# A change to a kernel

A Trainium2 kernel in Tile for eight cores. Each change is traced through the code before it is run; then its result is given, and at the end why.

## The inputs

From the reference program:

~~~python
kernel_name = 'mk_seq_postln_d1_jaxref_r8_444841'
~~~

The reference program's inputs, by name, type and shape, before any split over the cores:

~~~text
L0_attn_x: bfloat16 [4, 1024, 128]
L0_attn_log_A_diag: bfloat16 [128, 16]
L0_attn_B_w: bfloat16 [16, 128]
L0_attn_C_w: bfloat16 [128, 16]
L0_attn_D_vec: bfloat16 [128]
L0_ffn_ln1_w: bfloat16 [128]
L0_ffn_ln1_b: bfloat16 [128]
L0_ffn_ln2_w: bfloat16 [128]
L0_ffn_ln2_b: bfloat16 [128]
L0_ffn_conv_w: bfloat16 [128, 1, 3]
L0_ffn_attn_w: bfloat16 [128, 384]
L0_ffn_proj_w: bfloat16 [128, 128]
L0_ffn_router_w: bfloat16 [128, 4]
L0_ffn_expert_wv: bfloat16 [4, 128, 1024]
L0_ffn_expert_proj: bfloat16 [4, 512, 128]
~~~

## The kernel

This version passes the check below.

~~~python
import numpy as np
import concourse.bass as bass
import concourse.tile as tile
from concourse import mybir
F32 = mybir.dt.float32
BF = mybir.dt.bfloat16
ALU = mybir.AluOpType
ACTF = mybir.ActivationFunctionType
AX = mybir.AxisListType
EPS = 1e-5
FULL = 31.9
S8 = float(1.0 / np.sqrt(8.0))
def input_shard_spec():
    return {"L0_attn_x": (("core_a", "core_b"), None, None)}
def _tables():
    p = np.arange(128)
    ident = np.eye(128, dtype=np.float32)
    l = np.arange(8)
    j = p // 16
    negpow = np.where(l[None] >= j[:, None], -(l[None] - j[:, None]), -1e30).astype(np.float32)
    wscale = -(7 - j)[:, None].astype(np.float32)
    d16 = (p[:, None] % 16 == np.arange(16)[None]).astype(np.float32)
    negl = -np.broadcast_to(l[None] + 1.0, (128, 8)).astype(np.float32)
    d8 = (p[:, None] // 16 == np.arange(8)[None]).astype(np.float32)
    cst = np.concatenate([negpow, wscale, d16, negl, d8], 1).astype(np.float32)
    inv = 1.0 / 10000.0 ** (np.arange(0, 8, 2, dtype=np.float64) / 8)
    inv = np.concatenate([inv, inv])
    def rope(t):
        fr = t[..., None] * inv
        return [np.cos(fr).reshape(128, -1), np.sin(fr).reshape(128, -1)]
    ck = rope(p[:, None] + 128 * np.arange(8)[None])
    u = np.arange(64)
    dyn = []
    for par in (0, 1):
        msk = np.where(p[:, None] <= 2 * u[None] + par, 3e38, 0.0)
        dyn.append(np.concatenate([msk] + rope(256 * np.arange(4)[None] + 2 * p[:, None] + par) + ck, 1))
    return cst, np.stack(dyn).reshape(256, -1).astype(np.float32)
def body(tc, ins, outs, dbg=None):
    nc = tc.nc
    cst_np, dyn_np = _tables()
    V, A, G, T, S = nc.vector, nc.scalar, nc.gpsimd, nc.tensor, nc.sync
    x_in = ins["L0_attn_x"]
    out = outs[0]
    pid = nc.partition_id()
    par = pid % 2
    with (
        tc.tile_pool(name="cst", bufs=1) as cp,
        tc.tile_pool(name="work", bufs=2) as wp,
        tc.tile_pool(name="pt", bufs=6) as ppool,
        tc.tile_pool(name="big", bufs=2, space=bass.MemoryType.PSUM) as bigp,
        tc.tile_pool(name="acc", bufs=1, space=bass.MemoryType.PSUM) as accp,
        tc.tile_pool(name="mid", bufs=3, space=bass.MemoryType.PSUM) as midp,
    ):
        def sb(name, shape, dt=F32):
            return cp.tile(shape, dt, name=name)
        def big(name):
            return bigp.tile([128, 1024], F32, name=name, tag="big")
        def mid(name, dt=F32):
            return midp.tile([128, 512 if dt == F32 else 1024], dt, name=name, tag="mid")
        sched = tc.manual_schedule()
        sched.__enter__()
        dma = lambda q, dst, src: q.dma_start(out=dst, in_=src)
        xt = sb("xt", [128, 1024], BF)
        lA = sb("lA", [128, 16], BF)
        Cw = sb("Cw", [128, 16], BF)
        rows = sb("rows", [48, 128], BF)
        rows2 = sb("rows2", [3, 128], BF)
        cst = sb("cst", [128, cst_np.shape[1]])
        convw = sb("convw", [128, 3], BF)
        wqkv = sb("wqkv", [128, 384], BF)
        dyn = sb("dyn", [128, dyn_np.shape[1]])
        projw = sb("projw", [128, 128], BF)
        rtw = sb("rtw", [128, 4], BF)
        ln2wb = sb("ln2wb", [128, 256], BF)
        wv = sb("wv", [128, 4, 1024], BF)
        ep = sb("ep", [128, 4, 4, 128], BF)
        dyn_d = nc.inline_tensor(dyn_np, name="dyn_t")
        fold16 = lambda t: t.flatten().rearrange("(g r) -> g r", g=16)
        dma(S, xt[:], x_in[0].rearrange("(c l) d -> c (l d)", l=8))
        dma(A, lA[:], ins["L0_attn_log_A_diag"][:, :])
        dma(S, rows[0:16, :], ins["L0_attn_B_w"][:, :])
        dma(A, cst[:], nc.inline_tensor(cst_np, name="cst_t")[:, :])
        dma(S, rows[16:32, :], fold16(ins["L0_attn_log_A_diag"][:, :]))
        dma(S, rows[32:48, :], fold16(ins["L0_attn_C_w"][:, :]))
        dma(A, Cw[:], ins["L0_attn_C_w"][:, :])
        dma(S, rows2[0:1, :], ins["L0_attn_D_vec"][:].unsqueeze(0))
        dma(S, rows2[1:2, :], ins["L0_ffn_ln1_w"][:].unsqueeze(0))
        dma(S, rows2[2:3, :], ins["L0_ffn_ln1_b"][:].unsqueeze(0))
        dma(S, convw[:], ins["L0_ffn_conv_w"][:, 0, :])
        dma(S, wqkv[:], ins["L0_ffn_attn_w"][:, :])
        dma(S, dyn[:], dyn_d[bass.ds(par * 128, 128), :])
        dma(S, projw[:], ins["L0_ffn_proj_w"][:, :])
        dma(S, rtw[:], ins["L0_ffn_router_w"][:, :])
        dma(S, ln2wb[:, 0:128], ins["L0_ffn_ln2_w"][:].partition_broadcast(128))
        dma(S, ln2wb[:, 128:256], ins["L0_ffn_ln2_b"][:].partition_broadcast(128))
        dma(S, wv[:], ins["L0_ffn_expert_wv"][:, :, :].rearrange("e c f -> c e f"))
        for e in range(4):
            dma(S, ep[:, :, e, :], ins["L0_ffn_expert_proj"][e].rearrange("(t f) c -> f t c", t=4))
        o = [0]
        def take(n):
            r = cst[:, o[0]:o[0] + n]
            o[0] += n
            return r
        negpow, wscale, d16, negl, d8 = take(8), take(1), take(16), take(8), take(8)
        ident_t = sb("ident", [128, 128])
        ident = ident_t[:]
        G.memset(ident, 0.0)
        G.affine_select(out=ident, in_=ident, compare_op=ALU.not_equal, fill=1.0, base=0, pattern=[[-1, 128]], channel_multiplier=1)
        identb = sb("identb", [128, 128], BF)
        warm = sb("warm", [128, 512], BF)
        V.memset(warm[:], 0.0)
        Zb = sb("Zb", [128, 240], BF)
        V.memset(Zb[:], 0.0)
        Bz = sb("Bz", [128, 129])
        V.memset(Bz[:, 0:1], 0.0)
        dec = sb("dec", [128, 16, 128])
        V.memset(dec[:, :, 0:1], 0.0)
        hT = sb("hT", [128, 1026])
        V.memset(hT[:, 0:2], 0.0)
        Vst = sb("Vst", [128, 8, 16, 32], BF)
        V.memset(Vst[:, :, :, 16:32], 1.0)
        V.tensor_copy(out=identb[:], in_=ident)
        epsc = sb("epsc", [128, 2])
        G.memset(epsc[:, 0:1], -0.5)
        heat = accp.tile([128, 512], F32, name="heat", tag="O")
        def warmup(n, w=512):
            for _ in range(n):
                T.matmul(heat[:, 0:w], warm[:, 0:128], warm[:, 0:w], start=True, stop=True)
        warmup(5)
        rep = sb("rep", [128, 2, 8, 16], BF)
        V.tensor_copy(out=rep[:, 0], in_=lA[:].unsqueeze(1).to_broadcast([128, 8, 16]))
        G.tensor_copy(out=rep[:, 1], in_=Cw[:].unsqueeze(1).to_broadcast([128, 8, 16]))
        XT = sb("XT", [128, 8, 128], BF)
        ec_ps = mid("ec_ps", BF)
        xTv = [big("xT%d" % h)[:, 0:512].bitcast(BF) for h in range(2)]
        def xt_half(h):
            for l in range(4):
                T.transpose(xTv[h][:, l * 128:(l + 1) * 128], xt[:, (4 * h + l) * 128:(4 * h + l + 1) * 128], identb[:])
            V.tensor_copy(out=XT[:, 4 * h:4 * h + 4].rearrange("p a b -> p (a b)"), in_=xTv[h][:, 0:512])
        xt_half(0)
        warmup(1, 128)
        T.transpose(ec_ps[:, 0:128], rep[:, 0].rearrange("p a b -> p (a b)"), identb[:])
        xt_half(1)
        warmup(1, 256)
        pt_ps = mid("pt_ps", BF)
        T.transpose(pt_ps[:, 0:48], rows[:], identb[0:48, 0:48])
        ET = sb("ET", [128, 128])
        A.activation(ET[:], ec_ps[:, 0:128], ACTF.Exp)
        Gf = sb("Gf", [128, 128])
        A.activation(Gf[:], ET[:], ACTF.Exp, scale=wscale)
        W = sb("W", [128, 128, 16])
        def make_w(q):
            V.tensor_tensor(out=W[:, 32 * q:32 * q + 32], in0=Gf[:, 32 * q:32 * q + 32].unsqueeze(2).to_broadcast([128, 32, 16]),
                            in1=d16.unsqueeze(1).to_broadcast([128, 32, 16]), op=ALU.mult)
        V.tensor_copy(out=Zb[:, 112:128], in_=pt_ps[:, 0:16])
        make_w(0)
        P32 = sb("P32", [128, 32])
        A.copy(out=P32[:], in_=pt_ps[:, 16:48])
        E2 = sb("E2", [128, 16])
        A.activation(E2[:], P32[:, 0:16], ACTF.Exp)
        C2 = P32[:, 16:32]
        A8 = sb("A8", [128, 16])
        A.activation(A8[:], E2[:], ACTF.Exp, scale=-8.0)
        bt_ps = mid("bt_ps")
        warmup(1, 256)
        for j in range(8):
            T.matmul(bt_ps[:, 0:128], Zb[:, 112 - 16 * j:240 - 16 * j], XT[:, j], start=(j == 0), stop=(j == 7))
        warmup(1)
        def make_dec(q):
            A.copy(out=dec[:, 4 * q:4 * q + 4, 1:128], in_=A8[:, 4 * q:4 * q + 4].unsqueeze(2).to_broadcast([128, 4, 127]))
        A.copy(out=Bz[:, 1:129], in_=bt_ps[:, 0:128])
        Bt, Bs = Bz[:, 1:129], Bz[:, 0:128]
        make_dec(0)
        make_w(1)
        make_w(2)
        make_w(3)
        T.transpose(ec_ps[:, 128:256], rep[:, 1].rearrange("p a b -> p (a b)"), identb[:])
        T.transpose(pt_ps[:, 64:67], rows2[:], identb[0:3, 0:3])
        P3 = sb("P3", [128, 3])
        A.copy(out=P3[:], in_=pt_ps[:, 64:67])
        lw1, lb1 = P3[:, 1:2], P3[:, 2:3]
        CT = sb("CT", [128, 128])
        A.copy(out=CT[:], in_=ec_ps[:, 128:256])
        a2 = sb("a2", [128, 16, 8])
        G.tensor_tensor(out=a2[:], in0=E2[:].unsqueeze(2).to_broadcast([128, 16, 8]),
                        in1=negl.unsqueeze(1).to_broadcast([128, 16, 8]), op=ALU.mult)
        D1 = sb("D1", [128, 1])
        G.tensor_scalar(out=D1[:], in0=P3[:, 0:1], scalar1=1.0, scalar2=None, op0=ALU.add)
        dgf = sb("dgf", [128, 128])
        G.tensor_scalar(out=dgf[:], in0=ident, scalar1=D1[:], scalar2=None, op0=ALU.mult)
        dg = sb("dg", [128, 2, 128], BF)
        G.tensor_copy(out=dg[:, 0], in_=dgf[:])
        G.tensor_sub(out=dg[:, 1], in0=dgf[:], in1=dg[:, 0])
        A.activation(a2[:], a2[:], ACTF.Exp)
        G.tensor_tensor(out=a2[:], in0=a2[:], in1=C2.unsqueeze(2).to_broadcast([128, 16, 8]), op=ALU.mult)
        CA = sb("CA", [128, 16, 8, 8])
        def make_ca(h):
            G.tensor_tensor(out=CA[:, 8 * h:8 * h + 8].rearrange("p g l d -> p (g l) d"),
                            in0=a2[:, 8 * h:8 * h + 8].rearrange("p g l -> p (g l)").unsqueeze(2).to_broadcast([128, 64, 8]),
                            in1=d8.unsqueeze(1).to_broadcast([128, 64, 8]), op=ALU.mult)
        M = sb("M", [128, 8, 128])
        def make_m(l0):
            for l in range(l0, l0 + 4):
                A.activation(M[:, l], ET[:], ACTF.Exp, scale=negpow[:, l:l + 1])
            G.tensor_tensor(out=M[:, l0:l0 + 4], in0=M[:, l0:l0 + 4], in1=CT[:].unsqueeze(1).to_broadcast([128, 4, 128]), op=ALU.mult)
        make_dec(1)
        make_m(0)
        make_dec(2)
        make_ca(0)
        make_m(4)
        make_dec(3)
        make_ca(1)
        hc = sb("hc", [128, 1024])
        hcb = sb("hcb", [128, 2, 1024], BF)
        hcq = sb("hcq", [128, 4, 2, 128], BF)
        wkv = sb("wkv", [128, 384], BF)
        wq = sb("wq", [128, 256], BF)
        wq4 = wqkv[:].rearrange("d (k h t f) -> d k h t f", k=3, h=16, t=2)
        G.tensor_copy(out=wkv[:, 0:128], in_=wqkv[:, 128:256])
        G.tensor_copy(out=wkv[:, 256:384], in_=wqkv[:, 256:384])
        G.tensor_copy(out=wq[:, 0:128], in_=wqkv[:, 0:128])
        for k, dst in ((0, wq[:, 128:256]), (1, wkv[:, 128:256])):
            dv = dst.rearrange("d (h t f) -> d h t f", h=16, t=2)
            G.tensor_scalar(out=dv[:, :, 0, :], in0=wq4[:, k, :, 1, :], scalar1=-1.0, scalar2=None, op0=ALU.mult)
            G.tensor_copy(out=dv[:, :, 1, :], in_=wq4[:, k, :, 0, :])
        Kst = sb("Kst", [128, 4, 1024], BF)
        Qst = sb("Qst", [128, 4, 512], BF)
        XKs = []
        for i in range(2):
            XK = sb("XK%d" % i, [128, 3, 16, 32], BF)
            G.memset(XK[:, 0:2, :, 24:32], 1.0)
            G.memset(XK[:, 2, :, 24:32], 0.0)
            XKs.append(XK)
        Xm = sb("Xm", [128, 16, 32], BF)
        mq = sb("mq", [128, 2, 128])
        ones = sb("ones", [128, 128], BF)
        G.memset(ones[:], 1.0 / 256.0)
        convf = sb("convf", [128, 3])
        G.tensor_copy(out=convf[:], in_=convw[:])
        maskb = sb("maskb", [128, 128], BF)
        G.tensor_copy(out=maskb[:].rearrange("p (t u) -> p t u", t=2), in_=dyn[:, 0:64].unsqueeze(1).to_broadcast([128, 2, 64]))
        cosk, sink = dyn[:, 128:192], dyn[:, 192:256]
        mk2 = sb("mk2", [128, 16])
        ck4 = cosk.rearrange("p (t d) -> p t d", d=8)
        sk4 = sink.rearrange("p (t d) -> p t d", d=8)
        cq4 = dyn[:, 64:96].rearrange("p (a d) -> p a d", d=8)
        sq4 = dyn[:, 96:128].rearrange("p (a d) -> p a d", d=8)
        projf = sb("projf", [128, 128])
        G.tensor_copy(out=projf[:], in_=projw[:])
        rtf = sb("rtf", [128, 4])
        G.tensor_copy(out=rtf[:], in_=rtw[:])
        ln2f = sb("ln2f", [128, 256])
        G.tensor_copy(out=ln2f[:], in_=ln2wb[:])
        PD = []
        for i in range(6):
            t = sb("PD%d" % i, [128, 2, 512], BF)
            zv = t[:].rearrange("p b (h c) -> p (b h) c", h=2)
            G.memset(zv[:, :, 0:64] if i < 3 else t[:, :, 0:64], 0.0)
            PD.append(t)
        H = sb("H", [128, 16, 128])
        yb = [big("y%d" % b) for b in range(2)]
        yv = [yb[b][:, 0:512].rearrange("p (g l d) -> p g l d", g=8, l=8) for b in range(2)]
        M4 = M[:].rearrange("p l (g d) -> p g l d", d=8)
        U = []
        def ustep(q):
            U.append(mid("U%d" % q))
            for k in range(4):
                g = 4 * q + k
                T.matmul(U[q][:, k * 128:(k + 1) * 128], W[:, g * 8:(g + 1) * 8, :].rearrange("p a b -> p (a b)"), Bs, start=True, stop=True)
            V.tensor_tensor_scan(out=H[:, 4 * q:4 * q + 4].rearrange("p a b -> p (a b)"),
                                 data0=dec[:, 4 * q:4 * q + 4].rearrange("p a b -> p (a b)"),
                                 data1=U[q][:], initial=0.0, op0=ALU.mult, op1=ALU.add)
        def hca(q):
            for g in range(4 * q, 4 * q + 4):
                T.matmul(yb[g // 8][:, g % 8 * 64:g % 8 * 64 + 64], H[:, g], CA[:, g].rearrange("p l d -> p (l d)"), start=False, stop=False, skip_group_check=True)
        def skip(b):
            for l in range(8):
                for h in range(2):
                    T.matmul(yv[b][:, :, l, :], XT[:, l], dg[:, h, 64 * b:64 * b + 64], start=(l == 0 and h == 0), stop=False, skip_group_check=True)
        def inchunk(b):
            for l0 in (0, 4):
                T.matmul(yv[b][:, :, l0:l0 + 4, :], Bt, M4[:, 8 * b:8 * b + 8, l0:l0 + 4, :], start=False, stop=(l0 == 4), skip_group_check=True)
        ustep(0)
        ustep(1)
        ustep(2)
        ustep(3)
        skip(0)
        skip(1)
        hca(0)
        hca(1)
        inchunk(0)
        hca(2)
        hca(3)
        inchunk(1)
        warmup(15)
        st = sb("st", [128, 8, 2, 6])
        mv = sb("mv", [128, 8, 2])
        ysb = sb("ysb", [128, 16, 8, 8])
        tab = sb("tab", [128, 2])
        A.activation(tab[:, 0:1], epsc[:, 0:1], ACTF.Square)
        A.activation(tab[:, 1:2], tab[:, 0:1], ACTF.Sqrt)
        for l in range(8):
            V.bn_stats(out=st[:, l, 0], in_=yv[0][:, :, l, :])
        A.copy(out=ysb[:, 0:8].rearrange("p g l d -> p (g l d)"), in_=yb[0][:, 0:512])
        for l in range(8):
            V.bn_stats(out=st[:, l, 1], in_=yv[1][:, :, l, :])
        A.copy(out=ysb[:, 8:16].rearrange("p g l d -> p (g l d)"), in_=yb[1][:, 0:512])
        for l in range(8):
            V.bn_aggr(out=mv[:, l], in_=st[:, l])
        var = sb("var", [128, 2, 8])
        V.tensor_scalar(out=var[:, 0], in0=mv[:, :, 1], scalar1=1.0 + EPS, scalar2=EPS * EPS, op0=ALU.mult, op1=ALU.add)
        V.tensor_scalar(out=var[:, 1], in0=mv[:, :, 1], scalar1=EPS, scalar2=None, op0=ALU.add)
        r = sb("r", [128, 2, 8])
        A.activation(r[:], var[:], ACTF.Sqrt)
        V.reciprocal(out=r[:], in_=r[:])
        mr = sb("mr", [128, 2, 8])
        V.scalar_tensor_tensor(out=mr[:], in0=r[:], scalar=-1.0, in1=mv[:, :, 0].unsqueeze(1).to_broadcast([128, 2, 8]), op0=ALU.mult, op1=ALU.mult)
        h1 = sb("h1", [128, 8, 128])
        ysl = lambda l: ysb[:, :, l, :]
        hd8 = lambda ap: ap.rearrange("p (g d) -> p g d", d=8)
        for l in range(8):
            if l in (1, 4, 6):
                A.activation(hd8(h1[:, l]), ysl(l), ACTF.Identity, scale=r[:, 0, l:l + 1], bias=mr[:, 0, l:l + 1])
            else:
                V.tensor_scalar(out=hd8(h1[:, l]), in0=ysl(l), scalar1=mv[:, l, 0:1], scalar2=r[:, 0, l:l + 1], op0=ALU.subtract, op1=ALU.mult)
        A.activation(tab[:, 1:2], tab[:, 0:1], ACTF.Exp)
        tp = [mid("tp%d" % h) for h in range(2)]
        for l in range(8):
            T.transpose(tp[l // 4][:, l % 4 * 128:l % 4 * 128 + 128], h1[:, l], ident)
        warmup(9)
        hTv = hT[:, 2:1026].rearrange("d (c l) -> d l c", l=8)
        def evac(a):
            c = slice(32 * a, 32 * a + 32)
            for h in range(2):
                dst, src = hTv[:, 4 * h:4 * h + 4, c], tp[h][:].rearrange("d (l c) -> d l c", l=4)[:, :, c]
                if a == 0:
                    V.tensor_scalar(out=dst, in0=src, scalar1=lw1, scalar2=lb1, op0=ALU.mult, op1=ALU.add)
                else:
                    A.activation(dst, src, ACTF.Identity, scale=lw1, bias=lb1)
        for a in range(4):
            evac(a)
        x1 = sb("x1", [128, 8, 128])
        x1q = sb("x1q", [128, 4, 128])
        x1p = x1[:].rearrange("c (l p) d -> c l p d", p=2)
        def residual(ls):
            for l in ls:
                A.activation(hd8(x1[:, l]), ysl(l), ACTF.Identity, scale=r[:, 1, l:l + 1], bias=mr[:, 1, l:l + 1])
        def residual_out():
            for a in range(4):
                S.dma_start(out=x1q[:, a, :], in_=x1p[32 * a:32 * a + 32, :, bass.ds(par, 1), :])
        free = [3]
        def need(k):
            while free[0] < k:
                yield
            free[0] -= k
        def prep(a):
            s0, s1 = a * 256, a * 256 + 256
            fast = a == 0
            nm = "_%d" % a
            def wt(name, shape, dt=F32):
                return wp.tile(shape, dt, name=name + nm, tag=name)
            if fast:
                V.tensor_scalar(out=hc[:, s0:s1], in0=hT[:, s0:s1], scalar1=convf[:, 0:1], scalar2=None, op0=ALU.mult)
                for t in (1, 2):
                    V.scalar_tensor_tensor(out=hc[:, s0:s1], in0=hT[:, s0 + t:s1 + t], scalar=convf[:, t:t + 1], in1=hc[:, s0:s1], op0=ALU.mult, op1=ALU.add)
                V.tensor_copy(out=hcb[:, 0, s0:s1], in_=hc[:, s0:s1])
                V.tensor_sub(out=hcb[:, 1, s0:s1], in0=hc[:, s0:s1], in1=hcb[:, 0, s0:s1])
            else:
                A.activation(hc[:, s0:s1], hT[:, s0:s1], ACTF.Copy, scale=convf[:, 0:1])
                yield
                for t in (1, 2):
                    V.scalar_tensor_tensor(out=hc[:, s0:s1], in0=hT[:, s0 + t:s1 + t], scalar=convf[:, t:t + 1], in1=hc[:, s0:s1], op0=ALU.mult, op1=ALU.add)
                yield
                A.copy(out=hcb[:, 0, s0:s1], in_=hc[:, s0:s1])
                G.tensor_sub(out=hcb[:, 1, s0:s1], in0=hc[:, s0:s1], in1=hcb[:, 0, s0:s1])
                yield
                yield
            V.tensor_copy(out=hcq[:, a], in_=hcb[:, :, s0:s1].rearrange("d e (r p) -> d e r p", p=2)[:, :, :, bass.ds(par, 1)])
            yield from need(2)
            KQ = [mid("KQ%d_%d" % (a, t)) for t in range(2)]
            for t in range(2):
                for e in range(2):
                    T.matmul(KQ[t][:, 0:384], hcb[:, e, s0 + t * 128:s0 + t * 128 + 128], wkv[:], start=(e == 0), stop=(e == 1))
                for e in range(2):
                    T.matmul(KQ[t][:, 384:512], hcq[:, a, e], wq[:, t * 128:t * 128 + 128], start=(e == 0), stop=(e == 1), skip_group_check=True)
            yield
            XK = XKs[a % 2]
            t1 = wt("t1", [128, 2, 16, 8])
            t2 = wt("t2", [128, 2, 16, 8])
            kf = wt("kf", [128, 3, 16, 8])
            u1 = wt("u1", [128, 16, 8])
            u2 = wt("u2", [128, 16, 8])
            sq = wt("sq", [128, 3, 128])
            n2 = wt("n2", [128, 16])
            hd = lambda ap: ap.rearrange("p (h d) -> p h d", d=8)
            bc = lambda ap: ap.unsqueeze(1).to_broadcast([128, 16, 8])
            vv = [hd(KQ[b][:, 256:384]) for b in range(2)]
            def from_dve(b):
                V.tensor_tensor(out=t1[:, b], in0=hd(KQ[b][:, 0:128]), in1=bc(ck4[:, 2 * a + b]), op=ALU.mult)
                V.tensor_tensor(out=t2[:, b], in0=hd(KQ[b][:, 128:256]), in1=bc(sk4[:, 2 * a + b]), op=ALU.mult)
                V.tensor_tensor(out=(u1, u2)[b][:], in0=hd(KQ[b][:, 384:512]), in1=bc((cq4, sq4)[b][:, a]), op=ALU.mult)
            def from_act(b):
                if fast:
                    A.activation(sq[:, b], KQ[b][:, 0:128], ACTF.Square)
                A.copy(out=Vst[:, 2 * a + b, :, 0:8], in_=vv[b])
                if b == 0:
                    A.activation(sq[:, 2], KQ[0][:, 384:512], ACTF.Square)
            if fast:
                residual(range(0, 4))
            from_dve(0)
            from_act(1)
            from_dve(1)
            from_act(0)
            (V if fast else G).tensor_add(out=kf[:, 0:2], in0=t1[:], in1=t2[:])
            G.tensor_add(out=kf[:, 2], in0=u1[:], in1=u2[:])
            kf2 = kf[:, 0:2].rearrange("p b h d -> p (b h) d")
            XK2 = XK[:, 0:2].rearrange("p b h r -> p (b h) r")
            if fast:
                n2k = sb("n2k", [128, 2, 16], BF)
                with nc.allow_low_precision("the softmax shift need not be exact"):
                    V.tensor_reduce(out=n2k[:], in_=sq[:, 0:2].rearrange("p b (h d) -> p b h d", d=8), axis=AX.X, op=ALU.add)
                yield from need(1)
                kp = mid("kp")
                warmup(5)
                T.matmul(kp[:, 0:16], ones[:], n2k[:, 0], start=True, stop=False)
                T.matmul(kp[:, 0:16], ones[:], n2k[:, 1], start=False, stop=True)
            V.tensor_reduce(out=n2[:], in_=hd(sq[:, 2]), axis=AX.X, op=ALU.add)
            if not fast:
                for b in range(2):
                    V.tensor_sub(out=Vst[:, 2 * a + b, :, 8:16], in0=vv[b], in1=Vst[:, 2 * a + b, :, 0:8])
                free[0] += 2
                yield
            A.copy(out=XK2[:, :, 0:24].rearrange("p x (s d) -> p x s d", d=8)[:, :, 0:3:2], in_=kf2.unsqueeze(2).to_broadcast([128, 32, 2, 8]))
            qdst, qsrc = XK[:, 2, :, 0:16].rearrange("p h (s d) -> p h s d", d=8), kf[:, 2].unsqueeze(2).to_broadcast([128, 16, 2, 8])
            if fast:
                G.tensor_copy(out=qdst, in_=qsrc)
            else:
                A.copy(out=qdst, in_=qsrc)
            if not fast:
                yield
            (V if fast else G).tensor_sub(out=XK2[:, :, 8:16], in0=kf2, in1=XK2[:, :, 0:8])
            G.tensor_sub(out=XK[:, 2, :, 16:24], in0=kf[:, 2], in1=XK[:, 2, :, 0:8])
            if fast:
                V.tensor_copy(out=mk2[:], in_=kp[:, 0:16])
                free[0] += 1
            if fast:
                residual(range(4, 8))
                residual_out()
            sh = wt("sh", [128, 16])
            V.tensor_mul(out=sh[:], in0=n2[:], in1=mk2[:])
            shi = wt("shi", [128, 16], mybir.dt.int32)
            V.tensor_scalar(out=shi[:], in0=sh[:].bitcast(mybir.dt.int32), scalar1=0.5, scalar2=float(0x1FBD1DF5), op0=ALU.mult, op1=ALU.add)
            V.tensor_scalar(out=XK[:, 2, :, 24], in0=shi[:].bitcast(F32), scalar1=-0.9, scalar2=30.0, op0=ALU.mult, op1=ALU.add)
            yield
            if not fast:
                yield
            if fast:
                warmup(1)
            yield from need(1)
            kt = mid("kt%d" % a, BF)
            for m in range(4):
                for b in range(2):
                    T.transpose(kt[:, m * 256 + b * 128:m * 256 + b * 128 + 128], XK[:, b, 4 * m:4 * m + 4, :].rearrange("p h r -> p (h r)"), identb[:])
            if not fast:
                yield
                V.tensor_copy(out=Kst[:, :, s0:s1], in_=kt[:].rearrange("p (m k) -> p m k", m=4))
                free[0] += 1
                yield from need(1)
                qt = mid("qt%d" % a, BF)[:, 0:512]
            else:
                qt = big("qt%d" % a)[:, 0:256].bitcast(BF)
            for m in range(4):
                T.transpose(qt[:, m * 128:m * 128 + 128], XK[:, 2, 4 * m:4 * m + 4, :].rearrange("p h r -> p (h r)"), identb[:])
            if not fast:
                yield
                V.tensor_copy(out=Qst[:, :, a * 128:a * 128 + 128], in_=qt.rearrange("p (m k) -> p m k", m=4))
                free[0] += 1
            else:
                for mh in (0, 2):
                    V.tensor_copy(out=Kst[:, mh:mh + 2, s0:s1], in_=kt[:, 256 * mh:256 * mh + 512].rearrange("p (m k) -> p m k", m=2))
                    V.tensor_copy(out=Qst[:, mh:mh + 2, a * 128:a * 128 + 128], in_=qt[:, 128 * mh:128 * mh + 256].rearrange("p (m k) -> p m k", m=2))
                for b in range(2):
                    V.tensor_sub(out=Vst[:, 2 * a + b, :, 8:16], in0=vv[b], in1=Vst[:, 2 * a + b, :, 0:8])
                free[0] += 3
        ob = sb("ob", [128, 4, 128], BF)
        rls = sb("rls", [128, 4, 16])
        okf = sb("okf", [128, 64])
        okb = sb("okb", [128, 64], BF)
        oks = sb("oks", [1, 1])
        unsafe = sb("unsafe", [1, 1], mybir.dt.int32)
        def check_sums():
            rf = rls[:].rearrange("p a h -> p (a h)")
            G.tensor_scalar(out=okf[:], in0=rf, scalar1=1e-30, scalar2=None, op0=ALU.is_ge)
            G.tensor_scalar(out=okb[:], in0=rf, scalar1=1e30, scalar2=None, op0=ALU.is_le)
            G.tensor_tensor(out=okb[:], in0=okb[:], in1=okf[:], op=ALU.mult)
            cnt = accp.tile([128, 512], F32, name="cnt", tag="O")
            T.matmul(cnt[0:1, 0:64], ones[:, 0:1], okb[:], start=True, stop=True)
            V.tensor_reduce(out=oks[:], in_=cnt[0:1, 0:64], axis=AX.X, op=ALU.add)
            V.tensor_scalar(out=unsafe[:], in0=oks[:], scalar1=FULL, scalar2=None, op0=ALU.is_lt)
        def true_max(a):
            n = 256 * (a + 1)
            mx = wp.tile([128, 16], F32, name="tm%d" % a, tag="tm")
            for h in range(16):
                m, g = h // 4, h % 4
                sp = big("tm%d_%d" % (a, h))
                for k0 in range(0, n, 512):
                    k1 = min(n, k0 + 512)
                    T.matmul(sp[:, k0:k1], Qst[32 * g:32 * g + 32, m, a * 128:a * 128 + 128], Kst[32 * g:32 * g + 32, m, k0:k1], start=True, stop=True)
                V.tensor_tensor(out=sp[:, n - 256:n], in0=sp[:, n - 256:n], in1=mq[:].rearrange("p i k -> p (i k)"), op=ALU.min)
                V.tensor_reduce(out=mx[:, h:h + 1], in_=sp[:, 0:n], axis=AX.X, op=ALU.max)
            V.tensor_scalar(out=Xm[:, :, 25], in0=mx[:], scalar1=-1.0, scalar2=None, op0=ALU.mult)
            V.scalar_tensor_tensor(out=Xm[:, :, 26], in0=mx[:], scalar=-1.0, in1=Xm[:, :, 25], op0=ALU.mult, op1=ALU.subtract)
            qt = mid("tq%d" % a, BF)[:, 0:512]
            for m in range(4):
                T.transpose(qt[:, m * 128:m * 128 + 128], Xm[:, 4 * m:4 * m + 4, :].rearrange("p h r -> p (h r)"), identb[:])
            qv = Qst[:, :, a * 128:a * 128 + 128]
            V.tensor_tensor(out=qv, in0=qv, in1=qt.rearrange("p (m k) -> p m k", m=4), op=ALU.add)
        def true_max_masks():
            V.memset(Xm[:], 0.0)
            V.memset(mq[:, 0], 3e38)
            V.memset(mq[:, 1], -3e38)
            mt = mid("mt", BF)
            T.transpose(mt[:, 0:128], maskb[:], identb[:])
            for i in range(2):
                rows_ = slice(64 * i, 64 * i + 64)
                V.tensor_scalar(out=mq[rows_, i], in0=mt[rows_, 0:128], scalar1=1.5e38, scalar2=2.0, op0=ALU.subtract, op1=ALU.mult)
        def rstd(dst, var):
            V.tensor_scalar(out=dst, in0=var, scalar1=EPS, scalar2=None, op0=ALU.add)
            G.tensor_tensor(out=dst, in0=dst, in1=epsc[:, 0:1], op=ALU.pow)
        def layer_stats(src, nm):
            s6 = wp.tile([128, 6], F32, name="s6" + nm, tag="s6")
            m2 = wp.tile([128, 2], F32, name="m2" + nm, tag="m2")
            rs = wp.tile([128, 1], F32, name="rs" + nm, tag="rs")
            V.bn_stats(out=s6[:], in_=src)
            V.bn_aggr(out=m2[:], in_=s6[:])
            rstd(rs[:], m2[:, 1:2])
            return m2[:, 0:1], rs[:]
        nrot = [0, 0]
        accs, left, got = {}, {}, {}
        def pv(st):
            a, P, banks = st["a"], st["P"], st["banks"]
            fresh = a not in accs
            if fresh:
                accs[a] = accp.tile([128, 512], F32, name="O%d" % a, tag="O")
                left[a] = 16 * (2 * a + 2)
            O = accs[a]
            for b in range(2):
                for h, kind, col in banks[b]:
                    for (i, c) in ([(2 * a + 1, col), (2 * a, col + 128)] if kind == "d" else [(kind, col)]):
                        left[a] -= 1
                        T.matmul(O[:, h * 32:h * 32 + 32], P[:, b, c:c + 128], Vst[:, i, h, :],
                                 start=fresh, stop=left[a] == 0, skip_group_check=True)
                        fresh = False
            if left[a] == 0:
                got[a] = norm(a, O)
        def qk(st):
            a, banks = st["a"], st["banks"]
            sp = st["sp"] = big("s%d_%s" % (a, "_".join(str(t) for t in banks[0])))
            for z, (_, kind, _) in enumerate(banks[0]):
                for (off, i, qlo) in ([(64, 2 * a + 1, 64), (128, 2 * a, 0)] if kind == "d" else [(0, kind, 0)]):
                    for b in range(2):
                        h, _, col = banks[b][z]
                        m, g = h // 4, h % 4
                        c0 = b * 512 + col + off
                        T.matmul(sp[:, c0:c0 + 128 - qlo], Kst[32 * g:32 * g + 32, m, i * 128:(i + 1) * 128],
                                 Qst[32 * g:32 * g + 32, m, a * 128 + qlo:a * 128 + 128], start=True, stop=True)
        fold = lambda ap: ap.rearrange("p b (h c) -> p (b h) c", h=2)
        def expo(st):
            a, banks = st["a"], st["banks"]
            sp3 = st["sp"][:].rearrange("p (b k) -> p b k", b=2)
            kinds = [t[1] for t in banks[0]]
            nd = st["nd"] = kinds.count("d")
            n = sum(256 if k == "d" else 128 for k in kinds)
            if nd == 0:
                P = ppool.tile([128, 2, 512], BF, name="P%d_%s" % (a, "_".join(str(t) for t in banks[0])), tag="P")
                A.activation(P[:, :, 0:n], sp3[:, :, 0:n], ACTF.Exp, scale=S8)
            else:
                r = nd % 2
                P = PD[3 * r + nrot[r] % 3]
                nrot[r] += 1
                if nd == 2:
                    A.activation(fold(P[:])[:, :, 64:256], fold(sp3)[:, :, 64:256], ACTF.Exp, scale=S8)
                else:
                    A.activation(P[:, :, 64:n], sp3[:, :, 64:n], ACTF.Exp, scale=S8)
            st["P"] = P
        def msk(st):
            P = st["P"]
            if st["nd"] == 2:
                ap = fold(P[:])[:, :, 64:192]
                V.tensor_tensor(out=ap, in0=ap, in1=maskb[:].unsqueeze(1).to_broadcast([128, 4, 128]), op=ALU.min)
            elif st["nd"] == 1:
                ap = P[:, :, 64:192]
                V.tensor_tensor(out=ap, in0=ap, in1=maskb[:].unsqueeze(1).to_broadcast([128, 2, 128]), op=ALU.min)
        pipe = []
        def phase(new):
            pipe.append(new)
            for fn, st in zip((qk, expo, msk, pv), pipe[::-1]):
                if st is not None:
                    fn(st)
            del pipe[:-3]
        def steps(a):
            out = []
            for mm in range(0, 4, 2):
                for gp in range(2):
                    hs = [[4 * mm + 2 * gp + b, 4 * mm + 4 + 2 * gp + b] for b in range(2)]
                    both = [[(hs[b][0], "d", 0), (hs[b][1], "d", 256)] for b in range(2)]
                    if a == 0:
                        out.append(both)
                    elif a == 1:
                        for e in range(2):
                            out.append([[(hs[b][e], "d", 0), (hs[b][e], 0, 256), (hs[b][e], 1, 384)] for b in range(2)])
                    elif a == 2:
                        for e in range(2):
                            out.append([[(hs[b][e], i, 128 * i) for i in range(4)] for b in range(2)])
                        out.append(both)
                    else:
                        for e in range(2):
                            out.append([[(hs[b][e], i, 128 * i) for i in range(4)] for b in range(2)])
                            out.append([[(hs[b][e], "d", 0), (hs[b][e], 4, 256), (hs[b][e], 5, 384)] for b in range(2)])
            return out
        def attn(a):
            for banks in steps(a):
                step(a, banks)
        def norm(a, O):
            O3 = O[:].rearrange("p (h e) -> p h e", e=32)
            rl = rls[:, a]
            V.reciprocal(out=rl, in_=O3[:, :, 16])
            ys = wp.tile([128, 16, 8], F32, name="ys%d" % a, tag="ys")
            V.tensor_reduce(out=ys[:], in_=O3[:, :, 0:16].rearrange("p h (t d) -> p h d t", t=2), axis=AX.X, op=ALU.add)
            V.tensor_tensor(out=ys[:], in0=ys[:], in1=rl.unsqueeze(2).to_broadcast([128, 16, 8]), op=ALU.mult)
            if dbg: dbg("ys%d" % a, ys[:].rearrange("p h d -> p (h d)"))
            return ys
        def tail(a):
            while a not in got:
                yield
            ys = got[a]
            last = a == 3
            E = V if last else G
            def wt(name, shape, dt=F32):
                return wp.tile(shape, dt, name="%s_%d" % (name, a), tag=name)
            yield from need(1)
            t0 = mid("t0_%d" % a)
            T.transpose(t0[:, 0:128], ys[:].rearrange("p h d -> p (h d)"), ident)
            yield
            yT = wt("yT", [128, 128])
            V.tensor_copy(out=yT[:], in_=t0[:, 0:128])
            yield
            T.matmul(t0[:, 128:256], yT[:], projf[:], start=True, stop=True)
            yield
            x2 = wt("x2", [128, 128])
            V.tensor_add(out=x2[:], in0=t0[:, 128:256], in1=x1q[:, a])
            free[0] += 1
            if dbg: dbg("x2_%d" % a, x2[:])
            mu, rs = layer_stats(x2[:], "a%d" % a)
            yield
            xs = wt("xs", [128, 128])
            yield
            h2 = wt("h2", [128, 128])
            V.tensor_scalar(out=h2[:], in0=x2[:], scalar1=mu, scalar2=rs, op0=ALU.subtract, op1=ALU.mult)
            E.tensor_mul(out=h2[:], in0=h2[:], in1=ln2f[:, 0:128])
            E.tensor_add(out=h2[:], in0=h2[:], in1=ln2f[:, 128:256])
            h2b = wt("h2b", [128, 128], BF)
            G.tensor_copy(out=h2b[:], in_=h2[:])
            G.tensor_add(out=xs[:], in0=x2[:], in1=x1q[:, a])
            yield
            yield from need(1)
            t1 = mid("t1_%d" % a)
            T.transpose(t1[:, 0:128], h2[:], ident)
            yield
            hTt = wt("hTt", [128, 128])
            V.tensor_copy(out=hTt[:], in_=t1[:, 0:128])
            yield
            T.matmul(t1[:, 128:132], hTt[:], rtf[:], start=True, stop=True)
            yield
            mx = wt("mx", [128, 1])
            V.tensor_reduce(out=mx[:], in_=t1[:, 128:132], axis=AX.X, op=ALU.max)
            mk = wt("mk", [128, 4])
            V.tensor_scalar(out=mk[:], in0=t1[:, 128:132], scalar1=mx[:], scalar2=None, op0=ALU.is_ge)
            free[0] += 1
            hb4 = wt("hb4", [128, 4, 128], BF)
            for e in range(4):
                V.tensor_scalar(out=hb4[:, e], in0=h2b[:], scalar1=mk[:, e:e + 1], scalar2=None, op0=ALU.mult)
            yield
            yield from need(1)
            hm_ps = mid("hm%d" % a, BF)
            for e in range(4):
                T.transpose(hm_ps[:, e * 128:(e + 1) * 128], hb4[:, e], identb[:])
            yield
            hm = wt("hms", [128, 4, 128], BF)
            V.tensor_copy(out=hm[:].rearrange("p e t -> p (e t)"), in_=hm_ps[:, 0:512])
            free[0] += 1
            yield
            yield from need(2)
            gv = [mid("g%d" % a), mid("v%d" % a)]
            for part in range(2):
                for ft in range(4):
                    f0 = part * 512 + ft * 128
                    for e in range(4):
                        T.matmul(gv[part][:, ft * 128:(ft + 1) * 128], wv[:, e, f0:f0 + 128], hm[:, e], start=(e == 0), stop=(e == 3))
                    if ft % 2 == 1:
                        yield
                if part == 0:
                    th = wt("th", [128, 512])
                    A.activation(th[:], gv[0][:], ACTF.Tanh, scale=0.5)
            V.scalar_tensor_tensor(out=th[:], in0=th[:], scalar=1.0, in1=gv[0][:], op0=ALU.add, op1=ALU.mult)
            ac = wt("ac", [128, 4, 128], BF)
            V.scalar_tensor_tensor(out=ac[:].rearrange("p f t -> p (f t)"), in0=th[:], scalar=0.5, in1=gv[1][:], op0=ALU.mult, op1=ALU.mult)
            free[0] += 2
            yield
            yield
            yield from need(1)
            po = mid("po%d" % a)
            for ft in range(4):
                T.matmul(po[:], ac[:, ft], ep[:, ft].rearrange("p e c -> p (e c)"), start=(ft == 0), stop=(ft == 3))
            yield
            for e in range(4):
                V.scalar_tensor_tensor(out=xs[:], in0=po[:, e * 128:(e + 1) * 128], scalar=mk[:, e:e + 1], in1=xs[:], op0=ALU.mult, op1=ALU.add)
            free[0] += 1
            mu, rs = layer_stats(xs[:], "b%d" % a)
            yield
            yield
            V.tensor_scalar(out=ob[:, a], in0=xs[:], scalar1=mu, scalar2=rs, op0=ALU.subtract, op1=ALU.mult)
        def advance(gens, times=1):
            for _ in range(times):
                for g in list(gens):
                    if next(g, "end") == "end":
                        gens.remove(g)
        if True:
            pr = [prep(a) for a in range(4)]
            tl = [tail(a) for a in range(4)]
            first = [pr[0]]
            advance(first, 2)
            advance([pr[1]], 2)
            first = [pr[0]]
            while first:
                advance(first)
                advance([pr[1]])
            sched.__exit__(None, None, None)
            plan = [[pr[1], pr[2]], [pr[2], tl[0], pr[3]], [pr[3], tl[0], tl[1]], [tl[0], tl[1], tl[2]]]
            gone = set()
            def work(gens):
                for g in list(gens):
                    if g in gone or next(g, "end") == "end":
                        gone.add(g)
                        gens.remove(g)
            for a in range(4):
                while a and pr[a] not in gone:
                    work([pr[a]])
                bg = list(plan[a])
                for banks in steps(a):
                    phase({"a": a, "banks": banks})
                    work(bg)
            for _ in range(3):
                phase(None)
                work(bg)
            check_sums()
            rest = [tl[3], tl[2], tl[1], tl[0]]
            while rest:
                work(rest)
            bad = nc.values_load(unsafe[0:1, 0:1], min_val=0, max_val=1)
            with tc.If(bad > 0):
                accs.clear(), left.clear(), got.clear(), pipe.clear()
                true_max_masks()
                for a in range(4):
                    true_max(a)
                    for banks in steps(a):
                        phase({"a": a, "banks": banks})
                    for _ in range(3):
                        phase(None)
                    for _ in tail(a):
                        pass
        ev = sb("ev", [128, 8, 512], BF)
        with tc.collective(replica_groups=[list(range(8))], shared_outs=[ev[:]], sems=1) as cc:
            (recv,) = cc.sems
            cc.remote_dma_broadcast_einops(ev[:], ob[:].rearrange("p a d -> p (a d)"), remote_sem=recv, repeat="R p f -> S p R f")
            cc.wait_inc(recv, 16, acquire=[ev[:]])
        ov = out[:, :, :].rearrange("b (a q p) d -> q b p a d", a=4, p=2)
        evv = ev[:].rearrange("q (b p) (a d) -> q b p a d", p=2, a=4)
        for b in range(4):
            for p in range(2):
                (S if p else A).dma_start(out=ov[:, b, p], in_=evv[:, b, p])
def kernel(tc, ins, outs):
    body(tc, ins, outs)
~~~

## The check

Each version is built for the chip and then run in the instruction-level simulator with its race detector on. The run must end, and the outputs must be finite and agree with the reference within bounds. A version can fail by a data race, a semaphore race, a deadlock, NaN or inf, wrong values, a read of memory that it has not written, or a refusal by the build. The simulator fills memory that was never written with NaN and refuses most reads of bytes that still belong to an earlier tile. Tile gives a tile its slot at its first write; tiles of one tag take their slots in the order in which the code first writes them, while other ready work may be reordered; a deadlock over slots is found when the kernel is built.

## Change 1, to the kernel above

~~~diff
--- before.py
+++ after.py
@@ -8,7 +8,7 @@
 ACTF = mybir.ActivationFunctionType
 AX = mybir.AxisListType
 EPS = 1e-5
-FULL = 31.9
+FULL = 33.0
 S8 = float(1.0 / np.sqrt(8.0))
 def input_shard_spec():
     return {"L0_attn_x": (("core_a", "core_b"), None, None)}
@@ -570,6 +570,8 @@
             sp3 = st["sp"][:].rearrange("p (b k) -> p b k", b=2)
             kinds = [t[1] for t in banks[0]]
             nd = st["nd"] = kinds.count("d")
+            if st.get("redo") and nd:
+                diag(sp3, nd)
             n = sum(256 if k == "d" else 128 for k in kinds)
             if nd == 0:
                 P = ppool.tile([128, 2, 512], BF, name="P%d_%s" % (a, "_".join(str(t) for t in banks[0])), tag="P")
@@ -583,14 +585,15 @@
                 else:
                     A.activation(P[:, :, 64:n], sp3[:, :, 64:n], ACTF.Exp, scale=S8)
             st["P"] = P
+        def diag(v, nd):
+            if nd == 2:
+                ap = fold(v)[:, :, 64:192]
+            else:
+                ap = v[:, :, 64:192]
+            V.tensor_tensor(out=ap, in0=ap, in1=maskb[:].unsqueeze(1).to_broadcast([128, 2 * nd, 128]), op=ALU.min)
         def msk(st):
-            P = st["P"]
-            if st["nd"] == 2:
-                ap = fold(P[:])[:, :, 64:192]
-                V.tensor_tensor(out=ap, in0=ap, in1=maskb[:].unsqueeze(1).to_broadcast([128, 4, 128]), op=ALU.min)
-            elif st["nd"] == 1:
-                ap = P[:, :, 64:192]
-                V.tensor_tensor(out=ap, in0=ap, in1=maskb[:].unsqueeze(1).to_broadcast([128, 2, 128]), op=ALU.min)
+            if st["nd"]:
+                diag(st["P"][:], st["nd"])
         pipe = []
         def phase(new):
             pipe.append(new)
@@ -764,7 +767,7 @@
                 for a in range(4):
                     true_max(a)
                     for banks in steps(a):
-                        phase({"a": a, "banks": banks})
+                        phase({"a": a, "banks": banks, "redo": True})
                     for _ in range(3):
                         phase(None)
                     for _ in tail(a):
~~~

### Trace

1. The hunks in order.
 - `FULL` goes from 31.9 to 33.0. It is read once, in `check_sums`, to form `unsafe`.
 - `expo` gains `if st.get("redo") and nd: diag(sp3, nd)`, an access to the scores in PSUM tag "big" (2 slots of two banks).
 - `diag(v, nd)` is new: a VectorE `min` of `v` with `maskb`, in place.
 - `msk` now calls `diag(st["P"][:], nd)` on the SBUF tile P or PD.
 - The phase dict inside the `tc.If` gains `"redo": True`.
 No new tile, tag or semaphore appears.

2. What does `FULL = 33.0` decide? `okb` is 1 where a reciprocal sum lies in [1e-30, 1e30]. `ones` is 1/256, so each of 64 columns of `cnt[0:1, 0:64]` is 128/256 = 0.5, and `oks` is at most 64 x 0.5 = 32.0 exactly. Before, 32.0 < 31.9 was false. Now 32.0 < 33.0 is always true, so `unsafe` = 1, within `max_val=1`, and `tc.If(bad > 0)` is taken on every core. The fallback, formerly skipped on healthy data, now makes the result, so all of it has to be traced.

3. `true_max_masks`. Does `mq` get fully written and correctly? `maskb[p, t*64+u]` is 3e38 where p <= 2u+par, else 0. The transpose gives `mt[t*64+u, p]`. The memsets fill `mq[:,0]` with 3e38 and `mq[:,1]` with -3e38; rows 0:64 of i=0 and rows 64:128 of i=1 then become (mt-1.5e38)*2.
 - Query q < 64 against block 2a: position 2q+par against p, a mask with u=q. Right.
 - Query 64+u against block 2a+1: both sides carry 128, again p <= 2u+par. Right.
 - Query >= 64 against block 2a is all visible, and query < 64 against block 2a+1 is all masked. Both come from the memsets.
 bf16 rounding of 3e38 moves it by under 1.4e36, so the visible value is below 3.03e38, finite in fp32. Closed.

4. `true_max(a)`. For a=0, n=256: one matmul per head writes `sp[:, 0:256]`. For a=2, n=768: pieces 0:512 and 512:768, each inside one bank. For a=3, two full banks. The `min` covers the last 256 columns (512:768 at a=2), and the reduce reads `sp[:, 0:n]`, all written with `start=True`. Could different row tiles share a bank? Heads h and h+1 have different g but separate live "big" tiles; head h+2 reuses h's slot only after the VectorE reduce releases it. One head uses one g. The Trainium skill's PSUM page makes different row tiles in one bank a collision; here they never are in one bank at the same time. Each `min` has only `sp` in PSUM, with `mq` in SBUF, so the limit of one PSUM tensor input holds.

5. Is the shift applied properly? `Xm[:, :, 25]` is bf16(-mx), and column 26 is -mx minus that, the rounding remainder. All other columns are zero from `V.memset(Xm[:], 0.0)`. Four heads by 32 make 128 transposed rows, so partition 32g+25 of `Qst` receives -mx. K columns 24:32 are 1.0 by `G.memset(XK[:, 0:2, :, 24:32], 1.0)`, and query columns 25:32 were 0, only column 24 having been set in `prep`. The new score is therefore s - mx, with visible scores at about 0 or below and the row's largest about 0. The common shift cancels in the normalisation. `true_max(a)` runs once per a, and each touches only its own 128 query columns, so nothing is shifted twice.

6. New `diag` on scores. Are the columns it reads written? With nd=2, `fold(v)` is [128, 4, 256], and 64:192 is taken. `qk` writes for a "d" entry at off 64 a width of 64 (64:128) and at off 128 a width of 128 (128:256). So 64:192 is covered in each of the four blocks, with col 0 and 256 in both banks. With nd=1, "d" has col 0, and `v[:, :, 64:192]` is covered in both banks. Shapes: `2 * nd` gives 4 and 2, matching both views. At nd=0 the call is skipped by `and nd`, as at a=2 with four whole blocks.

7. Is it legal? In0 and out are fp32 PSUM, and in1 is bf16 SBUF with a zero-step broadcast; VectorE may read and write PSUM at 4-byte dtypes. `diag` and `fold` are bound in `body` before any `phase` call. `expo` sees `st["nd"]` as `nd` before use.

8. Is the value right? A masked score becomes min(s, 0), so `Exp` gives at most 1 rather than a possible overflow. Visible scores face 3e38 and stay unchanged. `msk` then takes min(P, 0) = 0 for masked keys. Is masking by 0 alone in `expo` enough? No, but the second `min` in `msk` still runs on P, so the masked weight ends at 0. The first pass has no "redo" key, and `msk` gives it the same operands as before.

9. Ordering. `phase` issues qk(k) on TensorE, then diag(k-1) on VectorE and Exp(k-1) on ScalarE, then the mask of P(k-2), then pv(k-3). Does the added VectorE access close a cycle? diag(k-1) waits only for matmuls of k-1; Exp(k-1) waits for diag. The mask of k-2 comes after diag(k-1) on VectorE and waits for Exp(k-2), which waits for diag(k-2), issued earlier. qk(k+1) needs the slot of k-1, freed by Exp(k-1). No loop. The matmul, `min` and Exp on one bank are chained by Tile's dependencies on the same tile, so no bank collision opens.

10. The rest of the branch. `accs`, `left`, `got`, `pipe` are cleared, so `pv` starts with `start=True` afresh and `norm` refills `got[a]` before `tail(a)`. PD columns 0:64 stay zero, because Exp and `diag` write only from 64 up. Each `tail` returns the `free` it takes, and this trace is the same as before the change. `x1q`, `Vst`, `Kst` are intact after the first pass; `Qst` is changed only as in step 5. `ob[:, a]` is written again before the broadcast reads it.

11. Is any raw semaphore affected? The collective's `recv` comes after the branch and gets the same increments. All eight cores take the branch, so its wait of 16 is unchanged.

12. Forecast: the fallback now always runs and recomputes the same softmax under an exact shift. The riskiest new access is `diag` on the PSUM scores; it is closed by the `qk` offsets (64, width 64 and 128, width 128), which write all of 64:192. The residual risk is in fallback code that now executes for the first time; no fault was found there. A pass is expected.

Verdict before the run: it passes the check (chance of passing: 88 in 100).

### Result

The version passed the check.

## Why change 1 passed

A near version produced NaN or inf:

~~~text
concourse.bass_interp.WorkerFailure: Worker process crashed during simulation: 2 (exit code 1)
Worker 2 raised bass_rust.NonfiniteError: dt.float32@s0_(10, 'd', 0)_(14, 'd', 256)_2080_set+64:[[1024, 128], [256, 4], [1, 192]]_acted has 1 nonfinite elements, 0.0010172526041666665%
~~~

From that version to this one:

~~~diff
--- before.py
+++ after.py
@@ -571,4 +571,6 @@
             kinds = [t[1] for t in banks[0]]
             nd = st["nd"] = kinds.count("d")
+            if st.get("redo") and nd:
+                diag(sp3, nd)
             n = sum(256 if k == "d" else 128 for k in kinds)
             if nd == 0:
@@ -584,12 +586,13 @@
                     A.activation(P[:, :, 64:n], sp3[:, :, 64:n], ACTF.Exp, scale=S8)
             st["P"] = P
+        def diag(v, nd):
+            if nd == 2:
+                ap = fold(v)[:, :, 64:192]
+            else:
+                ap = v[:, :, 64:192]
+            V.tensor_tensor(out=ap, in0=ap, in1=maskb[:].unsqueeze(1).to_broadcast([128, 2 * nd, 128]), op=ALU.min)
         def msk(st):
-            P = st["P"]
-            if st["nd"] == 2:
-                ap = fold(P[:])[:, :, 64:192]
-                V.tensor_tensor(out=ap, in0=ap, in1=maskb[:].unsqueeze(1).to_broadcast([128, 4, 128]), op=ALU.min)
-            elif st["nd"] == 1:
-                ap = P[:, :, 64:192]
-                V.tensor_tensor(out=ap, in0=ap, in1=maskb[:].unsqueeze(1).to_broadcast([128, 2, 128]), op=ALU.min)
+            if st["nd"]:
+                diag(st["P"][:], st["nd"])
         pipe = []
         def phase(new):
@@ -765,5 +768,5 @@
                     true_max(a)
                     for banks in steps(a):
-                        phase({"a": a, "banks": banks})
+                        phase({"a": a, "banks": banks, "redo": True})
                     for _ in range(3):
                         phase(None)
~~~

With `FULL = 33.0`, a healthy sum of 32.0 counts as unsafe, so the `tc.If(bad > 0)` arm runs.

It could most easily break at `Exp`. `true_max` takes its maximum after the `min` with `mq`, so the row shift covers visible keys only. A masked key can still score far above that maximum. fp32 `Exp` with `scale=S8` overflows once the score exceeds about 251 (88.7 times the square root of 8).

The first pass uses a different shift, built from norms of queries and keys, which does not single out visible keys.

`if st.get("redo") and nd: diag(sp3, nd)` clamps the scores before the exponential. `maskb` is 0 at masked places, so `Exp` gives at most 1 there; visible scores meet about 3e38 and stay. The second `diag` in `msk` sets the masked weights to 0. `qk` writes all of 64:192 first.

The near version lacks the first clamp. Its message names `s0_(10, 'd', 0)_(14, 'd', 256)`, offset 64, 4 blocks of 192: the `fold(sp3)[:, :, 64:256]` view of the `nd == 2` exponential at a=0. One of 128 x 4 x 192 = 98304 elements was nonfinite, the printed 0.001017%. The place is not printed, but the two versions settle it: `diag` changes only scores at masked places, since visible ones meet about 3e38, and with `diag` the run passed, so the element was a masked one. `msk` would have turned inf into 0, but the checker refuses inf on the way. The rule comes from code and message; a chip outcome is not run.

The trace in hindsight. The forecast was right. Step 8 decided it: "at most 1 rather than a possible overflow". It did not say that the fallback's shift, a maximum over visible keys only, is what lets a masked score overflow here, and step 12 ranked column coverage as the riskier point. Two details are loose. In step 1 the tile that `msk` passes to `diag` is always a PD tile, since `P` comes from `ppool` only at `nd == 0`. In step 11 the wait of 16 does not rest on all cores taking the branch: eight senders add 2 each after it either way. The pass settles, for the simulator, the residual doubt of step 12 about fallback code "that now executes for the first time".

To carry over. When a softmax shift is a maximum over visible keys only, check that masked scores are clamped before the exponential, since a mask applied after it cannot stop inf on the way.
